# A change to a kernel

A Trainium2 kernel in raw Bass. Each change is traced through the code before it is run; then its result is given, and at the end why.

## The inputs

From the reference program:

~~~python
kernel_name = 'mk_prb_d1_jaxref_r8_5e9536'
~~~

The reference program's inputs, by name, type and shape:

~~~text
L0_attn_x: float32 [8, 512, 256]
L0_attn_W_cq: float32 [256, 128]
L0_attn_q_scale: float32 [128]
L0_attn_W_dq_nope: float32 [128, 2048]
L0_attn_W_dq_rope: float32 [128, 1024]
L0_attn_W_ckv: float32 [256, 64]
L0_attn_kv_scale: float32 [64]
L0_attn_W_dk_nope: float32 [64, 2048]
L0_attn_W_dv: float32 [64, 2048]
L0_attn_W_krope: float32 [256, 64]
L0_attn_W_o: float32 [2048, 256]
L0_ffn_gate_w: float32 [256, 32]
L0_ffn_wg: float32 [32, 256, 96]
L0_ffn_wu: float32 [32, 256, 96]
L0_ffn_wd: float32 [32, 96, 256]
L0_ffn_sg: float32 [256, 192]
L0_ffn_su: float32 [256, 192]
L0_ffn_sd: float32 [192, 256]
~~~

## The kernel

This version passes the check below. Parts that the changes do not touch are left out, as marked.

~~~python
from contextlib import ExitStack
import concourse.bass as bass
from concourse import mybir
F32 = mybir.dt.float32
F32R = mybir.dt.float32r
BF16 = mybir.dt.bfloat16
I32 = mybir.dt.int32
U8 = mybir.dt.uint8
ALU = mybir.AluOpType
ACT = mybir.ActivationFunctionType
AX = mybir.AxisListType
P = 128
B, S, H = 8, 512, 256
TT = S // P
KC = H // P
NH, NOPE, ROPE, VD = 16, 128, 64, 128
# ... lines 17 to 23 left out
HB = B // 2
# ... lines 25 to 37 left out
PT_AT = [0, 512, 1024, 896]
PT_W = 1280
# ... lines 40 to 45 stand in the diff
    if dve is not None:
        dve.wait_ge(hi_sem, hi_value)
        dve.tensor_tensor(lo, src, hi.bitcast(F32), ALU.subtract).then_inc(lo_sem, 1)
def product3(pe, out, lhs, rhs, first, last, **kw):
    (lh, ll), (rh, rl) = lhs, rhs
    pe.matmul(out, lh, rh, start=first, stop=False, **kw)
    pe.matmul(out, lh, rl, start=False, stop=False, **kw)
    return pe.matmul(out, ll, rh, start=False, stop=last, **kw)
def build(nc, x, wc, wqr, nopeT, dkT, dvT, wo, qscale, kvscale, rope, route_row, tile_no, wgu, wd, sgu, sd, out):
    with ExitStack() as top:
        def sem(name):
            return top.enter_context(nc.semaphore(name))
        def dram(name, shape, dt=F32):
            return nc.dram_tensor(name, shape, dt, kind="Internal").ap()
        xn_dram = dram("xn_dram", (NT, P, H))
# ... lines 61 to 67 stand in the diff
        sorted_y = dram("sorted_y", (NTILE * P, H))
        tile_expert = dram("tile_expert", (2, GSORT), U8)
        def sb(name, shape, dt=F32):
            return top.enter_context(nc.sbuf_tensor(name, shape, dt))
# ... lines 72 to 77 left out
        mask = sb("mask_add", [P, S])
        done = HeadsDone(sem)
        owner_stored = sem("owner_stored")
        ps = top.enter_context(nc.psum_tensor("ps", [P, 8, 512], F32))
        with ExitStack() as ctx:
            attention(nc, ctx, sem, x, wc, wqr, nopeT, dkT, dvT, wo, qscale, kvscale, rope, route_row, tile_no, sgu, sd,
                      xn_dram, base_dram, nqt_dram, nkv_dram, kt_dram, wq_dram, wvo_dram, sorted_x, tile_expert,
                      comb, slot_of, slot_top, slot_no, ident, owner, owner_stored, mask, done, ps)
        with ExitStack() as ctx:
            last = LastHeads(nc, ctx, sem)
            experts(nc, sem, last, rope, nqt_dram, kt_dram, nkv_dram, wq_dram, wvo_dram, done,
                    wgu, wd, sorted_x, sorted_y, tile_expert, base_dram,
                    comb, slot_of, slot_top, slot_no, ident, owner_stored, ps, out)
            heads_last(nc, ctx, sem, last, mask, nqt_dram, nkv_dram, base_dram, sorted_y,
                       slot_no, ident, done, ps, out)
def attention(nc, ctx, sem, x, wc, wqr, nopeT, dkT, dvT, wo, qscale, kvscale, rope, route_row, tile_no, sgu, sd,
              xn_dram, base_dram, nqt_dram, nkv_dram, kt_dram, wq_dram, wvo_dram, sorted_x, tile_expert,
              comb, slot_of, slot_top, slot_no, ident, owner, owner_stored, mask, done, ps):
    def sb(name, shape, dt=F32):
# ... lines 97 to 103 stand in the diff
    nkv = [sb(f"f_nkv{i}", [P, TT, KVR]) for i in range(2)]
    x_res = sb("f_x_res", [P, TT, H])
# ... lines 106 to 118 left out
    earlier = latents(nc.sbuf_tensor("earlier", [P, P], BF16))
# ... lines 120 to 122 left out
    loaded = sem("weights_loaded")
# ... lines 124 to 131 left out
    with ExitStack() as pctx:
# ... lines 133 to 143 left out
        with nc.Block() as block:
            @block.sync
            def _(sp):
# ... lines 147 to 152 left out
                for dst, src in ((wc_sb, wc), (rope_sb, rope), (sgu_sb, sgu), (sd_sb, sd)):
                    sp.dma_start(dst[:], src).then_inc(loaded, 16)
                sp.dma_start(kvs_bc[:], kvscale.rearrange("(a r) -> a r", a=1).to_broadcast([P, KVR]))\
                  .then_inc(loaded, 16)
                sp.dma_start(route_c[:], route_row.to_broadcast([P, NSTEP + NE * NE])).then_inc(loaded, 16)
                sp.dma_start(tile_c[:], tile_no).then_inc(loaded, 16)
# ... lines 159 to 164 left out
                sp.wait_ge(loaded, 7 * 16)
            @block.gpsimd
            def _(pool):
# ... lines 168 to 181 left out
            def _(pe):
# ... lines 183 to 193 left out
            def _(act):
# ... lines 195 to 199 left out
            def _(dve):
# ... lines 201 to 210 left out
    with lctx:
        project(nc, lctx, sem, x_t, x_in, x_loaded, XBUF, wc_sb, sgu_sb, sd_sb, kvs_bc, kt_s, rope_sb, minus_half, ident, comb, ps,
                xn_dram, base_dram, nqt_dram, nkv_dram, kt_dram, tile_expert, zeros, zero_part, zeros_stored, EARLY,
                route_c, tile_c, earlier, every, slot_of, slot_top, slot_no, owner, owner_stored, nqt, nkv, x_res, done)
    heads_first(nc, ctx, sem, nqt, nkv, x_res, wq_s, wvo_s, kt_s, rope_sb, ident, mask, ps,
                nqt_dram, nkv_dram, wq_dram, wvo_dram, base_dram, xn_dram, sorted_x, slot_no, zeros, done)
def project(nc, ctx, sem, x_t, x_in, x_loaded, XBUF, wc_sb, sgu_sb, sd_sb, kvs_bc, kt_s, rope_sb, minus_half, ident, comb, ps,
            xn_dram, base_dram, nqt_dram, nkv_dram, kt_dram, tile_expert, zeros, zero_part, zeros_stored, EARLY,
            route_c, tile_c, earlier, every, slot_of, slot_top, slot_no, owner, owner_stored, f_nqt, f_nkv, x_res, done):
    def sb(name, shape, dt=F32):
        return ctx.enter_context(nc.sbuf_tensor(name, shape, dt))
# ... lines 222 to 227 left out
    xnt = [sb(f"xnt{i}", [P, KC, S]) for i in range(2)]
# ... lines 229 to 240 left out
    kb = sb("kb", [P, TT, ROPE])
# ... lines 242 to 247 stand in the diff
    top8 = sb("top8", [P, TT, 8])
# ... lines 249 to 263 left out
    turn_ps = ps[:, 0, :]
    at_ps = [ps[0:k, 1, first:first + P] for first, k in CHUNKS]
# ... lines 266 to 272 stand in the diff
    gu_ready, silu_done, act_ready = sem("sh_gu_ready"), sem("sh_silu"), sem("sh_act_ready")
# ... lines 274 to 280 left out
    kt_stored, owner_turned, owner_ready = sem("kt_stored"), sem("owner_turned"), sem("owner_ready")
# ... lines 282 to 294 left out
    with nc.Block() as block:
        @block.sync
        def _(sp):
# ... lines 298 to 305 left out
            def store_latents(i):
# ... lines 307 to 313 stand in the diff
                    store_latents(i - 1)
# ... lines 315 to 325 left out
            for i in range(B):
# ... lines 327 to 333 stand in the diff
                sp.dma_start(f_nkv[i][:], nkv_dram[0]).then_inc(done.nkv_loaded[i], 16)
            sp.dma_start(x_res[:], base_t[0]).then_inc(done.xres_loaded, 16)
# ... lines 336 to 343 left out
        def _(pool):
# ... lines 345 to 357 left out
        def _(pe):
# ... lines 359 to 451 left out
        def _(act):
            def tokens_copy(i, kc):
                act.wait_ge(xt_ready, KC * i + kc + 1)
                act.activation(xnt[i % 2][:, kc, :], turn_ps, ACT.Copy).then_inc(xt_copied, 1)
            def first():
                for kc in range(KC):
                    tokens_copy(0, kc)
# ... lines 459 to 465 stand in the diff
                for k, (first, w) in enumerate(((0, QR), (CKV, KVR))):
# ... lines 467 to 471 left out
            def turned(i, t):
                act.wait_ge(at_ready, TT * i + t + 1)
                for c, (_, k) in enumerate(CHUNKS):
                    ins = act.activation(at[0:k, c, :], at_ps[c], ACT.Copy)
                ins.then_inc(at_copied, 1)
            def body(i, j):
# ... lines 478 to 498 left out
                act.activation(nqt[:, 0, :], turn_ps, ACT.Copy).then_inc(nk_hi, 1)
                act.wait_ge(kp_ready, i + 1)
                act.wait_ge(nkv_stored, 16 * i + 16)
                act.activation(nkv[:], kp[:, :, 0:KVR], ACT.Copy).then_inc(nkv_ready, 1)
# ... lines 503 to 506 left out
        def _(dve):
# ... lines 508 to 521 left out
            def layer_norm_apply(i):
# ... lines 523 to 526 left out
                for t in range(TT):
                    dve.tensor_scalar(xn[:, t, :], x_in[i % XBUF][:, t, :], mv[i % 2][:, t, 0:1], rstd[:, t:t + 1],
                                      ALU.subtract, ALU.mult).then_inc(xn_ready, 1)
# ... lines 530 to 541 left out
            def latents(i):
# ... lines 543 to 552 left out
                dve.wait_ge(kp_parts, i + 1)
                dve.tensor_tensor(kp[:, :, KVR:P], ka[:], kb[:], ALU.add)
# ... lines 555 to 561 stand in the diff
                ins.then_inc(gate_chain, 1)
                dve.wait_ge(gate_chain, 1 + GATE_CHAIN * i + step)
# ... lines 564 to 666 left out
class HeadsDone:
    def __init__(self, sem):
        self.nqt_loaded = [sem(f"nqt_loaded{i}") for i in range(2)]
        self.nkv_loaded = [sem(f"nkv_loaded{i}") for i in range(2)]
# ... lines 671 to 676 stand in the diff
        self.lat_hi, self.lat_lo = sem("lat_hi"), sem("lat_lo")
        self.acc_ready, self.res_added, self.res_stored = sem("acc_ready"), sem("res_added"), sem("res_stored")
def heads_first(nc, ctx, sem, nqt, nkv, x_res, wq_s, wvo_s, kt_s, rope_sb, ident, mask, ps,
                nqt_dram, nkv_dram, wq_dram, wvo_dram, base_dram, xn_dram, sorted_x, slot_no, zeros, done):
    def sb(name, shape, dt=F32):
        return ctx.enter_context(nc.sbuf_tensor(name, shape, dt))
# ... lines 683 to 689 left out
    carrier = sb("f_carrier", [P, ROWS])
# ... lines 691 to 697 stand in the diff
    spread = sb("f_spread", [P, 2, TT, 2, KVR])
    one = sb("f_one", [P, 1])
    prob = sb("f_prob", [P, 2, TT, S])
    pt = sb("f_pt", [P, 2, PT_ALL])
    lat = sb("f_lat", [P, 2, S])
    lat_s = [sb("f_lat_hi", [P, NP_, S], F32R), sb("f_lat_lo", [P, NP_, S], F32R)]
    q_ps = ps[:, 0:2, :].rearrange("p b (t h c) -> p (b t) h c", t=2, h=2)
    qt_ps = [ps[:, 0, :], ps[:, 1, :]]
# ... lines 706 to 708 left out
    norms = pt[:, :, PT_W:PT_ALL]
# ... lines 710 to 716 stand in the diff
    lat_hi, lat_lo = done.lat_hi, done.lat_lo
    acc_ready, res_added, res_stored = done.acc_ready, done.res_added, done.res_stored
# ... lines 719 to 727 left out
    class Batches:
        def __init__(self, now, last, following):
            self.now, self.last, self.following = now, last, following
        def back(self, g, lag):
            if 0 <= g - lag < NH:
                return self.now, g - lag
            return None if g >= NH + lag or self.last is None else (self.last, g - lag + NH)
# ... lines 735 to 738 left out
        def piece(self, g):
            p, par = divmod(g, 2)
            if par == 0 and p in (QUART - 2, QUART - 1) and self.last is not None:
                return self.last, 1, p - QUART + 2
            if par == 0 and p in (NP_ - 2, NP_ - 1):
                return self.now, 0, p - NP_ + 2
            return None
# ... lines 746 to 759 left out
    with nc.Block() as block:
        @block.sync
        def _(sp):
# ... lines 763 to 765 left out
            def during(b):
                sp.wait_ge(q_ready, NP_ * b + QUART)
                sp.dma_start(nqt[0][:].bitcast(F32), nqt_dram[b + 1]).then_inc(nqt_loaded[0], 16)
# ... lines 769 to 771 left out
                sp.dma_start(nqt[1][:].bitcast(F32), nqt_dram[b + 1]).then_inc(nqt_loaded[1], 16)
# ... lines 773 to 795 left out
        def _(pool):
# ... lines 797 to 806 left out
            def latent_lo(b, q):
                pool.wait_ge(lat_hi, NP_ * b + q + 1)
                pool.tensor_tensor(lat_s[1][:, q, :], lat[:, q % 2, :], lat_s[0][:, q, :].bitcast(F32),
                                   ALU.subtract).then_inc(lat_lo, 1)
# ... lines 811 to 831 left out
        def _(pe):
# ... lines 833 to 838 stand in the diff
                    if t == 2 and after_piece is not None:
                        pe.wait_ge(res_added, after_piece)
                    mm = product3(pe, q_ps[:, t], [nqt[p // QUART][:, i, t * P:(t + 1) * P] for i in range(2)],
# ... lines 842 to 844 left out
            def queries_turn(b, p):
                pe.wait_ge(q_abs, NP_ * b + p + 1)
                pe.wait_ge(q_done, NP_ * b + p + 1)
                for i in range(2):
                    for t in range(TT):
                        mm = pe.transpose(qt_ps[i][:, t * P:(t + 1) * P], qp[:, t, i, :], ident[:])
                    mm.then_inc(qt_ready, 1)
            def scores(b, g, k):
                qt = Q_ORDER[k]
                if k == 0:
                    pe.wait_ge(qt_lo, NH * b + g + 1)
                if not (isinstance(b, int) and unit(b, g, k) < 2):
# ... lines 857 to 864 stand in the diff
                    if not (isinstance(b, int) and b == 0 and g == 0):
# ... lines 866 to 876 left out
                if now is not None:
                    b, g = now
                    for qt in range(TT):
                        pe.wait_ge(exp_done, unit(b, g, Q_ORDER.index(qt)) + 1)
                        for kt in range(qt + 1):
                            at = PT_AT[kt] + (qt - kt) * P
                            mm = pe.transpose(pt_ps[:, at:at + P], prob[:, g % 2, qt, kt * P:(kt + 1) * P], ident[:])
                if now is not None or before is not None:
                    mm.then_inc(pt_ready, 1)
            def values(b, p):
# ... lines 887 to 893 left out
                for kt in range(TT):
                    w = S - kt * P
                    for par in range(2):
                        mm = pe.matmul(o_ps[par * KVR:(par + 1) * KVR, kt * P:S], nkv[half][:, kt, :],
                                       pt[:, par, PT_AT[kt]:PT_AT[kt] + w], start=kt == 0, stop=kt == TT - 1,
                                       skip_group_check=True)
                mm.then_inc(pv_ready, 1)
            def piece(b, rnd, tp, bank_free):
                bank_free()
                pe.wait_ge(lat_lo, NP_ * b + QUART * (rnd + 1))
                for t in range(2):
                    for q in range(QUART * rnd, QUART * (rnd + 1)):
                        rows = slice((2 * tp + t) * P, (2 * tp + t + 1) * P)
                        mm = product3(pe, acc_ps[:, t, :], [a[:, q, rows] for a in lat_s],
                                      [w[:, q, :] for w in wvo_s], t == 0 and q % QUART == 0,
                                      t == 1 and q % QUART == QUART - 1, skip_group_check=True)
                mm.then_inc(acc_ready, 1)
            def step(bt, g):
# ... lines 912 to 918 stand in the diff
                    queries(*bt.next_pair(p), 4 * todo[0] + 2 * todo[1] + todo[2] + 1 if todo else None)
# ... lines 920 to 934 left out
            for tp in range(2):
                piece(HB - 1, 1, tp, lambda: pe.wait_ge(res_added, 4 * (HB - 1) + 2 + tp))
        @block.scalar
        def _(act):
            def queries_latent(b, p):
                act.wait_ge(q_ready, NP_ * b + p + 1)
# ... lines 941 to 947 stand in the diff
                i = g % 2
                act.wait_ge(max_ready, unit(b, g, k) + 1)
                act.activation(prob[:, i, qt, 0:w], prob[:, i, qt, 0:w], ACT.Exp, bias=negmax[:, i, qt:qt + 1],
                               scale=-1.0, accum_out=rowsum[:, g // 2 % 2, i, qt:qt + 1]).then_inc(exp_done, 1)
            def turned(now, before):
# ... lines 953 to 956 left out
                lo, hi = 512 if now is not None else PT_W, PT_W if before is None else PT_ALL
                if before is not None and not (isinstance(b, int) and NH * b + g < 4):
                    act.wait_ge(lat_normed, NP_ * b + g // 2 - 1)
                act.activation(pt[:, g % 2, lo:hi], pt_ps[:, lo:hi], ACT.Copy).then_inc(pt_act, 1)
            def latent_hi(b, q):
                act.wait_ge(lat_normed, NP_ * b + q + 1)
                act.activation(lat_s[0][:, q, :], lat[:, q % 2, :], ACT.Copy).then_inc(lat_hi, 1)
            def step(bt, g):
                p, par = divmod(g, 2)
                nxt = bt.next_pair(p)
                if g < NH and par == 0:
                    t = TILES * bt.now + p
                    if t >= ROWS:
# ... lines 970 to 977 stand in the diff
                    queries_latent(*nxt)
# ... lines 979 to 985 left out
                turned(bt.back(g, 1), bt.back(g, 3))
# ... lines 987 to 994 stand in the diff
            def queries_rope(b, p):
# ... lines 996 to 1002 left out
                dve.wait_ge(q_rope, NP_ * b + p + 1)
# ... lines 1004 to 1011 stand in the diff
                w = (qt + 1) * P
                dve.wait_ge(s_ready, unit(b, g, k) + 1)
                at = TT * (g % 2) + k
                dve.memset(carry[:, at:at + 1], 0.0)
                dve.tensor_tensor_reduce(prob[:, i, qt, 0:w], s_ps[k % 2][:, 0:w], mask[:, S - w:S], -1.0, -MASKED,
                                         ALU.add, ALU.min, negmax[:, i, qt:qt + 1]).then_inc(max_ready, 1)
# ... lines 1018 to 1040 left out
            def step(bt, g):
                p, par = divmod(g, 2)
                nxt = bt.next_pair(p)
# ... lines 1044 to 1060 left out
                if nxt and par == 0:
                    queries_rope(*nxt)
# ... lines 1063 to 1073 left out
def heads_last(nc, ctx, sem, last, mask, nqt_dram, nkv_dram, base_dram, sorted_y,
               slot_no, ident, done, ps, out):
    def sb(name, shape, dt=F32):
        return ctx.enter_context(nc.sbuf_tensor(name, shape, dt))
# ... lines 1078 to 1082 left out
    wq_s, wvo_s, rope_sb, kt, nqt, nkv, share = last.wq, last.wvo, last.rope, last.kt, last.nqt, last.nkv, last.share
# ... lines 1084 to 1086 left out
    carrier = sb("l_carrier", [P, 2])
# ... lines 1088 to 1094 stand in the diff
    spread = sb("l_spread", [P, 2, TT, 2, KVR])
    one = sb("l_one", [P, 1])
    prob = sb("l_prob", [P, 2, TT, S])
    pt = sb("l_pt", [P, 2, PT_ALL])
    lat = sb("l_lat", [P, 2, S])
    lat_s = [sb("l_lat_hi", [P, NP_, S], F32R), sb("l_lat_lo", [P, NP_, S], F32R)]
    q_ps = ps[:, 0:2, :].rearrange("p b (t h c) -> p (b t) h c", t=2, h=2)
    qt_ps = [ps[:, 0, :], ps[:, 1, :]]
    s_ps = [ps[:, 2, :], ps[:, 3, :]]
    pt_ps = ps[:, 4:7, :].rearrange("p b n -> p (b n)")
    o_ps = ps[:, 7, :]
    norms = pt[:, :, PT_W:PT_ALL]
# ... lines 1107 to 1113 stand in the diff
    lat_hi, lat_lo = done.lat_hi, done.lat_lo
    acc_ready, res_added, res_stored = done.acc_ready, done.res_added, done.res_stored
# ... lines 1116 to 1126 left out
    class Batches:
        def __init__(self, now, last, following):
            self.now, self.last, self.following = now, last, following
        def back(self, g, lag):
            if 0 <= g - lag < NH:
                return self.now, g - lag
            return None if g >= NH + lag or self.last is None else (self.last, g - lag + NH)
# ... lines 1134 to 1140 left out
        def to_merge(self, g):
            if g == QUART - 1 and self.last is not None:
                return self.last
            return self.now if g == NH + QUART - 1 else None
        def piece(self, g):
            p, par = divmod(g, 2)
            if par == 0 and p in (QUART - 2, QUART - 1) and self.last is not None:
                return self.last, 1, p - QUART + 2
            if par == 0 and p in (NP_ - 2, NP_ - 1):
                return self.now, 0, p - NP_ + 2
            return None
# ... lines 1152 to 1167 left out
    with nc.Block() as block:
        @block.sync
        def _(sp):
# ... lines 1171 to 1176 left out
            def during(b):
                sp.wait_ge(q_ready, NP_ * b + QUART)
                sp.dma_start(nqt[0][:].bitcast(F32), nqt_dram[b + 1]).then_inc(nqt_loaded[0], 16)
# ... lines 1180 to 1182 left out
                sp.dma_start(nqt[1][:].bitcast(F32), nqt_dram[b + 1]).then_inc(nqt_loaded[1], 16)
# ... lines 1184 to 1194 left out
        def _(pool):
# ... lines 1196 to 1202 left out
            def latent_lo(b, q):
                pool.wait_ge(lat_hi, NP_ * b + q + 1)
                pool.tensor_tensor(lat_s[1][:, q, :], lat[:, q % 2, :], lat_s[0][:, q, :].bitcast(F32),
                                   ALU.subtract).then_inc(lat_lo, 1)
# ... lines 1207 to 1226 left out
        def _(pe):
# ... lines 1228 to 1233 stand in the diff
                    pe.wait_ge(last.loaded, 16 * last.LOADS)
                for t in range(TT):
                    if t == 2 and after_piece is not None:
                        pe.wait_ge(res_added, after_piece)
                    mm = product3(pe, q_ps[:, t], [nqt[p // QUART][:, i, t * P:(t + 1) * P] for i in range(2)],
# ... lines 1239 to 1241 left out
            def queries_turn(b, p):
                pe.wait_ge(q_abs, NP_ * b + p + 1)
                pe.wait_ge(q_done, NP_ * b + p + 1)
                for i in range(2):
                    for t in range(TT):
                        mm = pe.transpose(qt_ps[i][:, t * P:(t + 1) * P], qp[:, t, i, :], ident[:])
                    mm.then_inc(qt_ready, 1)
            def scores(b, g, k):
                qt = Q_ORDER[k]
                if k == 0:
                    pe.wait_ge(qt_lo, NH * b + g + 1)
                if not (isinstance(b, int) and unit(b, g, k) < 2):
# ... lines 1254 to 1261 stand in the diff
                    if not (b == HB and g == 0):
# ... lines 1263 to 1273 left out
                if now is not None:
                    b, g = now
                    for qt in range(TT):
                        pe.wait_ge(exp_done, unit(b, g, Q_ORDER.index(qt)) + 1)
                        for kt in range(qt + 1):
                            at = PT_AT[kt] + (qt - kt) * P
                            mm = pe.transpose(pt_ps[:, at:at + P], prob[:, g % 2, qt, kt * P:(kt + 1) * P], ident[:])
                if now is not None or before is not None:
                    mm.then_inc(pt_ready, 1)
            def values(b, p):
# ... lines 1284 to 1290 left out
                for kt in range(TT):
                    w = S - kt * P
                    for par in range(2):
                        mm = pe.matmul(o_ps[par * KVR:(par + 1) * KVR, kt * P:S], nkv[half][:, kt, :],
                                       pt[:, par, PT_AT[kt]:PT_AT[kt] + w], start=kt == 0, stop=kt == TT - 1,
                                       skip_group_check=True)
                mm.then_inc(pv_ready, 1)
            def piece(b, rnd, tp, bank_free):
                bank_free()
                pe.wait_ge(lat_lo, NP_ * b + QUART * (rnd + 1))
                for t in range(2):
                    for q in range(QUART * rnd, QUART * (rnd + 1)):
                        rows = slice((2 * tp + t) * P, (2 * tp + t + 1) * P)
                        mm = product3(pe, acc_ps[:, t, :], [a[:, q, rows] for a in lat_s],
                                      [w[:, q, :] for w in wvo_s], t == 0 and q % QUART == 0,
                                      t == 1 and q % QUART == QUART - 1, skip_group_check=True)
                mm.then_inc(acc_ready, 1)
            def step(bt, g):
# ... lines 1309 to 1315 stand in the diff
                    queries(*bt.next_pair(p), 4 * todo[0] + 2 * todo[1] + todo[2] + 1 if todo else None)
# ... lines 1317 to 1331 left out
            for tp in range(2):
                piece(B - 1, 1, tp, lambda: pe.wait_ge(res_added, 4 * (B - 1) + 2 + tp))
        @block.scalar
        def _(act):
# ... lines 1336 to 1343 left out
            def queries_latent(b, p):
                act.wait_ge(q_ready, NP_ * b + p + 1)
# ... lines 1346 to 1352 stand in the diff
                i = g % 2
                act.wait_ge(max_ready, unit(b, g, k) + 1)
                act.activation(prob[:, i, qt, 0:w], prob[:, i, qt, 0:w], ACT.Exp, bias=negmax[:, i, qt:qt + 1],
                               scale=-1.0, accum_out=rowsum[:, g // 2 % 2, i, qt:qt + 1]).then_inc(exp_done, 1)
            def turned(now, before):
# ... lines 1358 to 1361 left out
                lo, hi = 512 if now is not None else PT_W, PT_W if before is None else PT_ALL
                if before is not None and not (isinstance(b, int) and NH * b + g < 4):
                    act.wait_ge(lat_normed, NP_ * b + g // 2 - 1)
                act.activation(pt[:, g % 2, lo:hi], pt_ps[:, lo:hi], ACT.Copy).then_inc(pt_act, 1)
            def latent_hi(b, q):
                act.wait_ge(lat_normed, NP_ * b + q + 1)
                act.activation(lat_s[0][:, q, :], lat[:, q % 2, :], ACT.Copy).then_inc(lat_hi, 1)
            def step(bt, g):
                p, par = divmod(g, 2)
                nxt = bt.next_pair(p)
# ... lines 1372 to 1374 left out
                c = bt.gathered_tile(g, 2 * PACE + 1)
# ... lines 1376 to 1383 stand in the diff
                    queries_latent(*nxt)
# ... lines 1385 to 1391 left out
                turned(bt.back(g, 1), bt.back(g, 3))
# ... lines 1393 to 1400 stand in the diff
            def queries_rope(b, p):
# ... lines 1402 to 1410 left out
            def add_row(c, par, n, k):
# ... lines 1412 to 1417 left out
                dve.scalar_tensor_tensor(total[par][:], rows[par][:, k, :], share[:, c, k:k + 1],
# ... lines 1419 to 1426 stand in the diff
                w = (qt + 1) * P
                dve.wait_ge(s_ready, unit(b, g, k) + 1)
                at = TT * (g % 2) + k
                dve.memset(carry[:, at:at + 1], 0.0)
                dve.tensor_tensor_reduce(prob[:, i, qt, 0:w], s_ps[k % 2][:, 0:w], mask[:, S - w:S], -1.0, -MASKED,
                                         ALU.add, ALU.min, negmax[:, i, qt:qt + 1]).then_inc(max_ready, 1)
# ... lines 1433 to 1466 left out
            def step(bt, g):
                p, par = divmod(g, 2)
                nxt = bt.next_pair(p)
# ... lines 1470 to 1483 left out
                if nxt and par == 1:
                    queries_lo(*nxt, 0)
                    queries_lo(*nxt, 1)
# ... lines 1487 to 1493 left out
                if nxt and par == 0:
                    queries_rope(*nxt)
# ... lines 1496 to 1501 left out
            dve.wait_ge(last.loaded, 16 * last.LOADS)
# ... lines 1503 to 1508 left out
class LastHeads:
    def __init__(self, nc, ctx, sem):
        def sb(name, shape, dt=F32):
            return ctx.enter_context(nc.sbuf_tensor(name, shape, dt))
        self.wq = [sb("l_wq_hi_h", [P, NH, P], F32R), sb("l_wq_lo_h", [P, NH, P], F32R)]
# ... lines 1514 to 1525 stand in the diff
        for k in range(2):
# ... lines 1527 to 1533 stand in the diff
    def find_shares(self, dve, c, comb, slot_of, slot_top):
        t = GATHERED[c]
# ... lines 1536 to 1538 left out
def experts(nc, sem, last, rope, nqt_dram, kt_dram, nkv_dram, wq_dram, wvo_dram, done,
            wgu, wd, sorted_x, sorted_y, tile_expert, base_dram,
            comb, slot_of, slot_top, slot_no, ident, owner_stored, ps, out):
    with ExitStack() as ctx:
        combine = Combine(nc, ctx, sem, base_dram, sorted_y[0:GSORT * P], comb, slot_of, slot_top, slot_no, out)
        sorted_tiles(nc, ctx, sem, last, rope, nqt_dram, kt_dram, nkv_dram, wq_dram, wvo_dram, done, comb, slot_of, slot_top,
                     combine, wgu, wd, sorted_x, sorted_y, tile_expert, owner_stored, ident, ps)
class Combine:
    def __init__(self, nc, ctx, sem, base_dram, sorted_y, comb, slot_of, slot_top, slot_no, out):
        def sb(name, shape, dt=F32):
            return ctx.enter_context(nc.sbuf_tensor(f"{name}_b", shape, dt))
# ... lines 1550 to 1566 left out
    def load_base(self, sp, m, par=0):
        sp.wait_ge(self.s["summed"], TOPK * m + (TOPK + 1 - TOPK * self.nbuf))
        sp.dma_start(self.base[par][:], self.base_dram[m]).then_inc(self.base_loaded[par], 16)
    def store(self, sp, m, par=0):
# ... lines 1571 to 1596 left out
    def add(self, dve, m, k, before=None, par=0):
        before = m if before is None else before
# ... lines 1599 to 1605 left out
        last = (self.base if k == 0 else self.sum)[par]
        dve.wait_ge(self.s["summed"], TOPK * m + TOPK + k)
        dve.scalar_tensor_tensor(self.sum[par][:], self.rows[par][u][:, place, :], self.share[:, k:k + 1],
                                 last[:], ALU.mult, ALU.add).then_inc(self.s["summed"], 1)
        if place == 0 and not (isinstance(m, int) and m + self.nbuf >= NT):
            self.copy_indices(dve, m + self.nbuf, u, par)
def sorted_tiles(nc, ctx, sem, last, rope, nqt_dram, kt_dram, nkv_dram, wq_dram, wvo_dram, done, comb, slot_of, slot_top,
                 combine, wgu, wd, sorted_x, sorted_y, tile_expert, owner_stored, ident, ps):
    def sb(name, shape, dt=F32):
        return ctx.enter_context(nc.sbuf_tensor(name, shape, dt))
# ... lines 1616 to 1660 left out
    with nc.Block() as block:
        @block.sync
        def _(sp):
# ... lines 1664 to 1699 left out
        def _(pool):
# ... lines 1701 to 1708 left out
        def _(pe):
            pe.wait_ge(expert_loaded, 16)
            words = expert_row[:].bitcast(I32)
            def steps(i, js):
                read = {}
# ... lines 1714 to 1761 left out
        def _(act):
# ... lines 1763 to 1785 left out
        def _(dve):
# ... lines 1787 to 1860 left out
~~~

## The check

Each version is built for the chip and then run in the instruction-level simulator with its race detector on. The run must end, and the outputs must be finite and agree with the reference within bounds. A version can fail by a data race, a semaphore race, a deadlock, NaN or inf, wrong values, a read of memory that it has not written, or a refusal by the build. The simulator fills memory that was never written with NaN and refuses most reads of bytes that still belong to an earlier tile.

## Change 1, to the kernel above

~~~diff
--- before.py
+++ after.py
@@ -40,6 +40,7 @@
 NORM_W = 2 * P
 PT_ALL = PT_W + NORM_W
 Q_ORDER = [3, 2, 1, 0]
+SMALL = S // 2
 def split(dve, act, hi, lo, src, hi_sem, hi_value, lo_sem, hi_inc=1):
     if act is not None:
         act.activation(hi, src, ACT.Copy).then_inc(hi_sem, hi_inc)
@@ -61,7 +62,7 @@
         base_dram = dram("base_dram", (NT, P, H))
         nqt_dram = dram("nqt_dram", (B, P, 2, S))
         nkv_dram = dram("nkv_dram", (B, P, TT, KVR))
-        kt_dram = dram("kt_dram", (B - HB, P, 2, S))
+        kt_dram = dram("kt_dram", (B - HB, P, 2, S)), dram("ktf_dram", (B - HB, P, SMALL))
         wq_dram = dram("wq_dram", (2, P, NH, P))
         wvo_dram = dram("wvo_dram", (2, P, NP_, H))
         sorted_x = dram("sorted_x", (NTILE * P, H))
@@ -97,7 +98,7 @@
         return ctx.enter_context(nc.sbuf_tensor(name, shape, dt))
     wq_s = [sb("wq_hi", [P, NH, P], F32R), sb("wq_lo", [P, NH, P], F32R)]
     wvo_s = [sb("wvo_hi", [P, NP_, H], F32R), sb("wvo_lo", [P, NP_, H], F32R)]
-    kt_s = [sb("kt_hi", [P, HB, S], F32R), sb("kt_lo", [P, HB, S], F32R)]
+    kt_s = [sb("kt_hi", [P, HB, S], F32R), sb("kt_lo", [P, HB, S], F32R), sb("kt_f", [P, HB, SMALL])]
     rope_sb = sb("rope_sb", [P, 2, TT, 2, ROPE])
     minus_half = sb("minus_half", [P, 2 * TT])
     nqt = [sb(f"f_nqt{i}", [P, 2, S], F32R) for i in range(2)]
@@ -242,6 +243,7 @@
     nkv = sb("nkv_out", [P, TT, KVR])
     nqt = sb("nqt_out", [P, 2, S], F32R)
     kt_out = sb("kt_out", [P, 2, S], F32R)
+    ktf_out = sb("ktf_out", [P, SMALL])
     expg = sb("expg", [P, TT, NE])
     gate = sb("gate", [P, TT, NE])
     score = sb("score", [P, TT, NE + 2])
@@ -266,7 +268,7 @@
     gu_ps, out_ps = ps[:, 6, 0:2 * FSH], ps[:, 7, 0:H]
     owner_ps = ps[0:2, 3, 0:P]
     def keys(i):
-        return (kt_s[0][:, i, :], kt_s[1][:, i, :]) if i < HB else (kt_out[:, 0, :], kt_out[:, 1, :])
+        return [k[:, i, :] for k in kt_s] if i < HB else (kt_out[:, 0, :], kt_out[:, 1, :], ktf_out[:])
     var_ready, rstd_ready, xn_ready = sem("var_ready"), sem("rstd_ready"), sem("xn_ready")
     norm_chain, gate_chain = sem("norm_chain"), sem("gate_chain")
     xt_ready, xt_copied = sem("xt_ready"), sem("xt_copied")
@@ -307,7 +309,8 @@
                 sp.wait_ge(nk_lo, 2 * i + 2)
                 sp.dma_start(nqt_dram[i], nqt[:].bitcast(F32)).then_inc(nq_stored, 16)
                 if i >= HB:
-                    sp.dma_start(kt_dram[i - HB], kt_out[:].bitcast(F32)).then_inc(kt_stored, 16)
+                    sp.dma_start(kt_dram[0][i - HB], kt_out[:].bitcast(F32)).then_inc(kt_stored, 16)
+                    sp.dma_start(kt_dram[1][i - HB], ktf_out[:]).then_inc(kt_stored, 16)
             def body(i, j):
                 if i > 0:
                     store_base(i - 1)
@@ -327,7 +330,7 @@
                 body(i, i + 1 if i + 1 < B else None)
             store_base(B - 1)
             store_latents(B - 1)
-            sp.wait_ge(kt_stored, 16 * (B - HB))
+            sp.wait_ge(kt_stored, 32 * (B - HB))
             for i in range(2):
                 sp.dma_start(f_nqt[i][:].bitcast(F32), nqt_dram[0]).then_inc(done.nqt_loaded[i], 16)
             for i in range(2):
@@ -459,7 +462,8 @@
             def keys_hi(i):
                 act.wait_ge(nk_ready, 2 * i + 2)
                 if i > HB:
-                    act.wait_ge(kt_stored, 16 * (i - HB))
+                    act.wait_ge(kt_stored, 32 * (i - HB))
+                act.activation(keys(i)[2], turn_ps[:, 0:SMALL], ACT.Copy)
                 act.activation(keys(i)[0], turn_ps, ACT.Copy).then_inc(nk_hi, 1)
             def squares(i, t):
                 act.wait_ge(c_ready, TT * i + t + 1)
@@ -555,7 +559,7 @@
                 dve.tensor_tensor(kp[:, :, 0:KVR], tkv[:], kvs_bc[:].unsqueeze(1).to_broadcast([P, TT, KVR]),
                                   ALU.mult).then_inc(kp_ready, 1)
             def latents_lo(i, k):
-                hi, lo = (nqt[:, 0, :], nqt[:, 1, :]) if k == 0 else keys(i)
+                hi, lo = (nqt[:, 0, :], nqt[:, 1, :]) if k == 0 else keys(i)[0:2]
                 dve.wait_ge(nk_hi, 2 * i + k + 1)
                 dve.tensor_tensor(lo, turn_ps, hi.bitcast(F32), ALU.subtract).then_inc(nk_lo, 1)
             def gate_chained(i, step, ins):
@@ -671,6 +675,7 @@
         self.xres_loaded = sem("xres_loaded")
         self.q_ready, self.q_abs, self.q_rope, self.q_done = sem("q_ready"), sem("q_abs"), sem("q_rope"), sem("q_done")
         self.qt_ready, self.qt_hi, self.qt_lo = sem("qt_ready"), sem("qt_hi"), sem("qt_lo")
+        self.qt_copied = sem("qt_copied")
         self.s_ready, self.max_ready, self.exp_done = sem("s_ready"), sem("max_ready"), sem("exp_done")
         self.rinv_ready, self.spread_ready = sem("rinv_ready"), sem("spread_ready")
         self.pt_dve, self.pv_ready, self.lat_normed = sem("pt_dve"), sem("pv_ready"), sem("lat_normed")
@@ -691,7 +696,8 @@
     qp = sb("f_qp", [P, TT, 2, P])
     qa = sb("f_qa", [P, TT, 2, ROPE])
     qb = sb("f_qb", [P, TT, 2, ROPE])
-    qt_s = [[[sb(f"f_qt{i}{j}_{k}", [P, S], F32R) for k in ("hi", "lo")] for j in range(2)] for i in range(2)]
+    qt_s = [[[sb(f"f_qt{i}{j}_{k}", [P, SMALL], F32R) for k in ("hi", "lo")] for j in range(2)] for i in range(2)]
+    qt_f = [[sb(f"f_qt{i}{j}", [P, SMALL]) for j in range(2)] for i in range(2)]
     negmax = sb("f_negmax", [P, 2, TT])
     rowsum = sb("f_rowsum", [P, 2, 2, TT])
     rinv = sb("f_rinv", [P, 2, 2, TT])
@@ -710,7 +716,7 @@
     acc_ps = ps[:, 1, :].rearrange("p (t n) -> p t n", t=2)
     nqt_loaded, nkv_loaded, xres_loaded = done.nqt_loaded, done.nkv_loaded, done.xres_loaded
     q_ready, q_abs, q_rope, q_done = done.q_ready, done.q_abs, done.q_rope, done.q_done
-    qt_ready, qt_hi, qt_lo = done.qt_ready, done.qt_hi, done.qt_lo
+    qt_ready, qt_hi, qt_lo, qt_copied = done.qt_ready, done.qt_hi, done.qt_lo, done.qt_copied
     s_ready, max_ready, exp_done = done.s_ready, done.max_ready, done.exp_done
     rinv_ready, spread_ready = done.rinv_ready, done.spread_ready
     pt_dve, pv_ready, lat_normed = done.pt_dve, done.pv_ready, done.lat_normed
@@ -833,6 +839,7 @@
             def queries(b, p, after_piece=None):
                 if not (isinstance(b, int) and b == 0 and p == 0):
                     pe.wait_ge(qt_lo, NH * b + 2 * p)
+                    pe.wait_ge(qt_copied, NH * b + 2 * p)
                 if p % QUART == 0:
                     pe.wait_ge(nqt_loaded[p // QUART], 16 * b + 16)
                 for t in range(TT):
@@ -857,8 +864,14 @@
                     pe.wait_ge(max_ready, unit(b, g, k) - 1)
                 w = (qt + 1) * P
                 s = s_ps[k % 2]
-                product3(pe, s[:, 0:w], [a[:, qt * P:w] for a in qt_s[g // 2 % 2][g % 2]],
-                         [a[:, b, 0:w] for a in kt_s], True, True).then_inc(s_ready, 1)
+                if w > SMALL:
+                    mm = product3(pe, s[:, 0:w], [a[:, qt * P - SMALL:w - SMALL] for a in qt_s[g // 2 % 2][g % 2]],
+                                  [a[:, b, 0:w] for a in kt_s[0:2]], True, True)
+                else:
+                    pe.wait_ge(qt_copied, NH * b + g + 1)
+                    mm = pe.matmul(s[:, 0:w], qt_f[g // 2 % 2][g % 2][:, qt * P:w],
+                                   kt_s[2][:, b, 0:w], start=True, stop=True)
+                mm.then_inc(s_ready, 1)
             def turn(now, before):
                 if now is not None:
                     b, g = now
@@ -912,7 +925,10 @@
                 p, par = divmod(g, 2)
                 todo = bt.piece(g)
                 if todo:
-                    piece(*todo, lambda: pe.wait_ge(qt_lo, NH * bt.now + 2 * p + 2))
+                    def read():
+                        pe.wait_ge(qt_lo, NH * bt.now + 2 * p + 2)
+                        pe.wait_ge(qt_copied, NH * bt.now + 2 * p + 2)
+                    piece(*todo, read)
                 if g < NH:
                     scores(bt.now, g, 0)
                 if par == 0 and bt.next_pair(p):
@@ -941,7 +957,10 @@
                 act.activation(qp[:, :, :, 0:KVR], q_ps[:, :, :, 0:KVR], ACT.Copy).then_inc(q_abs, 1)
             def queries_hi(b, p, i):
                 act.wait_ge(qt_ready, NH * b + 2 * p + i + 1)
-                act.activation(qt_s[p % 2][i][0][:], qt_ps[i], ACT.Copy).then_inc(qt_hi, 1)
+                act.activation(qt_s[p % 2][i][0][:], qt_ps[i][:, SMALL:S], ACT.Copy).then_inc(qt_hi, 1)
+            def queries_copy(b, p, i):
+                act.wait_ge(qt_ready, NH * b + 2 * p + i + 1)
+                act.activation(qt_f[p % 2][i][:], qt_ps[i][:, 0:SMALL], ACT.Copy).then_inc(qt_copied, 1)
             def exps(b, g, k):
                 qt = Q_ORDER[k]
                 w = (qt + 1) * P
@@ -970,8 +989,9 @@
                         act.wait_ge(scattered[t % ROWS], 16 * TOPK * (t // ROWS))
                     act.dma_start(xn_row[t % ROWS][:], xn_dram[t]).then_inc(row_loaded[t % ROWS], 16)
                 if nxt and par == 1:
-                    queries_hi(*nxt, 0)
-                    queries_hi(*nxt, 1)
+                    for i in range(2):
+                        queries_hi(*nxt, i)
+                        queries_copy(*nxt, i)
                 if g < NH:
                     exps(bt.now, g, 0)
                 if nxt and par == 0:
@@ -987,8 +1007,9 @@
                 if g < NH:
                     exps(bt.now, g, 3)
             queries_latent(0, 0)
-            queries_hi(0, 0, 0)
-            queries_hi(0, 0, 1)
+            for i in range(2):
+                queries_hi(0, 0, i)
+                queries_copy(0, 0, i)
             pipeline(step)(act)
         @block.vector
         def _(dve):
@@ -1004,8 +1025,9 @@
                 dve.tensor_tensor(qp[:, :, :, KVR:P], qa[:], qb[:], ALU.add).then_inc(q_done, 1)
             def queries_lo(b, p, i):
                 dve.wait_ge(qt_hi, NH * b + 2 * p + i + 1)
+                dve.wait_ge(qt_copied, NH * b + 2 * p + i + 1)
                 hi, lo = qt_s[p % 2][i]
-                dve.tensor_tensor(lo[:], qt_ps[i], hi[:].bitcast(F32), ALU.subtract).then_inc(qt_lo, 1)
+                dve.tensor_tensor(lo[:], qt_ps[i][:, SMALL:S], hi[:].bitcast(F32), ALU.subtract).then_inc(qt_lo, 1)
             def maxima(b, g, k):
                 qt = Q_ORDER[k]
                 i = g % 2
@@ -1088,7 +1110,8 @@
     qp = sb("l_qp", [P, TT, 2, P])
     qa = sb("l_qa", [P, TT, 2, ROPE])
     qb = sb("l_qb", [P, TT, 2, ROPE])
-    qt_s = [[[sb(f"l_qt{i}{j}_{k}", [P, S], F32R) for k in ("hi", "lo")] for j in range(2)] for i in range(2)]
+    qt_s = [[[sb(f"l_qt{i}{j}_{k}", [P, SMALL], F32R) for k in ("hi", "lo")] for j in range(2)] for i in range(2)]
+    qt_f = [[sb(f"l_qt{i}{j}", [P, SMALL]) for j in range(2)] for i in range(2)]
     negmax = sb("l_negmax", [P, 2, TT])
     rowsum = sb("l_rowsum", [P, 2, 2, TT])
     rinv = sb("l_rinv", [P, 2, 2, TT])
@@ -1107,7 +1130,7 @@
     acc_ps = ps[:, 1, :].rearrange("p (t n) -> p t n", t=2)
     nqt_loaded, nkv_loaded, xres_loaded = done.nqt_loaded, done.nkv_loaded, done.xres_loaded
     q_ready, q_abs, q_rope, q_done = done.q_ready, done.q_abs, done.q_rope, done.q_done
-    qt_ready, qt_hi, qt_lo = done.qt_ready, done.qt_hi, done.qt_lo
+    qt_ready, qt_hi, qt_lo, qt_copied = done.qt_ready, done.qt_hi, done.qt_lo, done.qt_copied
     s_ready, max_ready, exp_done = done.s_ready, done.max_ready, done.exp_done
     rinv_ready, spread_ready = done.rinv_ready, done.spread_ready
     pt_dve, pv_ready, lat_normed = done.pt_dve, done.pv_ready, done.lat_normed
@@ -1228,6 +1251,7 @@
             def queries(b, p, after_piece=None):
                 if not (isinstance(b, int) and b == 0 and p == 0):
                     pe.wait_ge(qt_lo, NH * b + 2 * p)
+                    pe.wait_ge(qt_copied, NH * b + 2 * p)
                 if p % QUART == 0:
                     pe.wait_ge(nqt_loaded[p // QUART], 16 * b + 16)
                 if b == HB and p == 0:
@@ -1254,8 +1278,14 @@
                     pe.wait_ge(max_ready, unit(b, g, k) - 1)
                 w = (qt + 1) * P
                 s = s_ps[k % 2]
-                product3(pe, s[:, 0:w], [a[:, qt * P:w] for a in qt_s[g // 2 % 2][g % 2]],
-                         [kt[b - HB][:, i, 0:w] for i in range(2)], True, True).then_inc(s_ready, 1)
+                if w > SMALL:
+                    mm = product3(pe, s[:, 0:w], [a[:, qt * P - SMALL:w - SMALL] for a in qt_s[g // 2 % 2][g % 2]],
+                                  [kt[b - HB][:, i, 0:w] for i in range(2)], True, True)
+                else:
+                    pe.wait_ge(qt_copied, NH * b + g + 1)
+                    mm = pe.matmul(s[:, 0:w], qt_f[g // 2 % 2][g % 2][:, qt * P:w],
+                                   last.kt_f[b - HB][:, 0:w], start=True, stop=True)
+                mm.then_inc(s_ready, 1)
             def turn(now, before):
                 if now is not None:
                     b, g = now
@@ -1309,7 +1339,10 @@
                 p, par = divmod(g, 2)
                 todo = bt.piece(g)
                 if todo:
-                    piece(*todo, lambda: pe.wait_ge(qt_lo, NH * bt.now + 2 * p + 2))
+                    def read():
+                        pe.wait_ge(qt_lo, NH * bt.now + 2 * p + 2)
+                        pe.wait_ge(qt_copied, NH * bt.now + 2 * p + 2)
+                    piece(*todo, read)
                 if g < NH:
                     scores(bt.now, g, 0)
                 if par == 0 and bt.next_pair(p):
@@ -1346,7 +1379,10 @@
                 act.activation(qp[:, :, :, 0:KVR], q_ps[:, :, :, 0:KVR], ACT.Copy).then_inc(q_abs, 1)
             def queries_hi(b, p, i):
                 act.wait_ge(qt_ready, NH * b + 2 * p + i + 1)
-                act.activation(qt_s[p % 2][i][0][:], qt_ps[i], ACT.Copy).then_inc(qt_hi, 1)
+                act.activation(qt_s[p % 2][i][0][:], qt_ps[i][:, SMALL:S], ACT.Copy).then_inc(qt_hi, 1)
+            def queries_copy(b, p, i):
+                act.wait_ge(qt_ready, NH * b + 2 * p + i + 1)
+                act.activation(qt_f[p % 2][i][:], qt_ps[i][:, 0:SMALL], ACT.Copy).then_inc(qt_copied, 1)
             def exps(b, g, k):
                 qt = Q_ORDER[k]
                 w = (qt + 1) * P
@@ -1376,8 +1412,9 @@
                 if c is not None:
                     keep_total(c, c % 2)
                 if nxt and par == 1:
-                    queries_hi(*nxt, 0)
-                    queries_hi(*nxt, 1)
+                    for i in range(2):
+                        queries_hi(*nxt, i)
+                        queries_copy(*nxt, i)
                 if g < NH:
                     exps(bt.now, g, 0)
                 if nxt and par == 0:
@@ -1393,8 +1430,9 @@
                 if g < NH:
                     exps(bt.now, g, 3)
             queries_latent(HB, 0)
-            queries_hi(HB, 0, 0)
-            queries_hi(HB, 0, 1)
+            for i in range(2):
+                queries_hi(HB, 0, i)
+                queries_copy(HB, 0, i)
             pipeline(step)(act)
         @block.vector
         def _(dve):
@@ -1419,8 +1457,9 @@
                                          (base if k == 0 else total)[par][:], ALU.mult, ALU.add).then_inc(totalled, 1)
             def queries_lo(b, p, i):
                 dve.wait_ge(qt_hi, NH * b + 2 * p + i + 1)
+                dve.wait_ge(qt_copied, NH * b + 2 * p + i + 1)
                 hi, lo = qt_s[p % 2][i]
-                dve.tensor_tensor(lo[:], qt_ps[i], hi[:].bitcast(F32), ALU.subtract).then_inc(qt_lo, 1)
+                dve.tensor_tensor(lo[:], qt_ps[i][:, SMALL:S], hi[:].bitcast(F32), ALU.subtract).then_inc(qt_lo, 1)
             def maxima(b, g, k):
                 qt = Q_ORDER[k]
                 i = g % 2
@@ -1514,12 +1553,13 @@
         self.wvo = [sb("l_wvo_hi_h", [P, NP_, H], F32R), sb("l_wvo_lo_h", [P, NP_, H], F32R)]
         self.rope = sb("l_rope_h", [P, TT, 2, ROPE])
         self.kt = [sb(f"l_kt{i}", [P, 2, S], F32R) for i in range(B - HB)]
+        self.kt_f = [sb(f"l_ktf{i}", [P, SMALL]) for i in range(B - HB)]
         self.nqt = [sb(f"l_nqt{i}", [P, 2, S], F32R) for i in range(2)]
         self.nkv = [sb(f"l_nkv{i}", [P, TT, KVR]) for i in range(2)]
         self.share = sb("l_share", [P, len(GATHERED), TOPK])
         self.found = sb("l_found", [P, TOPK, NE])
         self.loaded = sem("l_weights_loaded")
-        self.LOADS = 2 + 2 + 1 + B - HB
+        self.LOADS = 2 + 2 + 1 + 2 * (B - HB)
     def load(self, sp, rope, nqt_dram, kt_dram, nkv_dram, wq_dram, wvo_dram, done):
         for k in range(2):
             sp.dma_start(self.wq[k][:].bitcast(F32), wq_dram[k]).then_inc(self.loaded, 16)
@@ -1527,7 +1567,8 @@
             sp.dma_start(self.wvo[k][:].bitcast(F32), wvo_dram[k]).then_inc(self.loaded, 16)
         sp.dma_start(self.rope[:], rope[:, 0]).then_inc(self.loaded, 16)
         for b in range(B - HB):
-            sp.dma_start(self.kt[b][:].bitcast(F32), kt_dram[b]).then_inc(self.loaded, 16)
+            sp.dma_start(self.kt[b][:].bitcast(F32), kt_dram[0][b]).then_inc(self.loaded, 16)
+            sp.dma_start(self.kt_f[b][:], kt_dram[1][b]).then_inc(self.loaded, 16)
         for i in range(2):
             sp.dma_start(self.nqt[i][:].bitcast(F32), nqt_dram[HB]).then_inc(done.nqt_loaded[i], 16)
             sp.dma_start(self.nkv[i][:], nkv_dram[HB]).then_inc(done.nkv_loaded[i], 16)
~~~

### Trace

1. Hunks in order.
- `SMALL = S // 2` is 256.
- `kt_dram` becomes a pair of DRAM tensors; the second is (4, P, 256).
- `kt_s` gains `kt_f` [P, 4, 256] F32; `project` gains `ktf_out` [P, 256].
- `keys(i)` returns three views; `store_latents` issues a second DMA on `kt_stored`; its waits go from 16 to 32 per batch.
- `keys_hi` adds an ACT copy of `turn_ps[:, 0:SMALL]` (bank 0); `latents_lo` takes `keys(i)[0:2]`.
- `HeadsDone` gains `qt_copied`.
- Both head phases: `qt_s` shrinks to 256 columns, `qt_f` is new, `scores` has an F32 branch, `queries_copy` is added on ACT, and `queries`, `read` and `queries_lo` wait on `qt_copied`.
- `LastHeads` gains `kt_f`, a larger `LOADS`, and four more loads.

2. `kt_dram`. The printed uses are `kt_dram[0][i - HB]` and `kt_dram[1][i - HB]` in the store, and `kt_dram[0][b]` and `kt_dram[1][b]` in the load. Shapes are [P, 2, 512] and [P, 256] on both sides. Elsewhere the name is only passed on in the printed calls. The call of `load` lies in the omitted lines of `sorted_tiles`.

3. `keys(i)`. For i = 0, the list gives `kt_hi[:, 0, :]` and `kt_lo[:, 0, :]` at 512 wide, and `kt_f[:, 0, :]` at 256 wide. For i = 4..7 it is a tuple of three. Unpacking `keys(i)[0:2]` gives two values in either case. The new activation reads [P, 256] of PSUM and writes [P, 256] F32 of SBUF, legal for ScalarE.

4. Is the unsignalled activation into `keys(i)[2]` ordered before its readers? It sits directly before `act.activation(keys(i)[0], ...).then_inc(nk_hi, 1)`. The Trainium skill's PSUM page calls ScalarE's queue strict FIFO, and its semaphore increments fire on instruction completion, so the second copy's increment follows the first copy. DVE waits `nk_hi` >= 2i+2, then raises `nk_lo`; SP waits `nk_lo` >= 2i+2 before the `ktf_out` DMA. For i < 4 the readers are the scores in the later block. Does bank 0 see two engines at once? DVE's read waits on the later ACT copy, so the early one is already finished.

5. `kt_stored`. i = 4: no wait, two DMAs, count 32. `keys_hi(5)` waits 32 before it overwrites `kt_out` and `ktf_out`. Could DMAs of i = 5 help meet that 32? They need `nk_lo` >= 12, which follows `nk_hi` 12, which follows that very wait. So only the two earlier DMAs can supply 32. i = 7 waits 96; the end waits 32*4 = 128, and four batches supply 4*32 = 128. Data is therefore landed before the later load.

6. Score slices. `Q_ORDER` = [3, 2, 1, 0].
- qt = 3: w = 512, stationary columns 384-256 : 512-256 = 128:256, keys 0:512.
- qt = 2: w = 384, columns 0:128, keys 0:384.
- qt = 1: w = 256, not above 256, so `qt_f[:, 128:256]` and `kt_f` 0:256.
- qt = 0: w = 128, columns 0:128 and keys 0:128.

The hi/lo tiles hold `qt_ps[i][:, 256:512]`, and `qt_f` holds 0:256, which agrees. Key columns 0:256 in `kt_f` are the first half of `turn_ps`. All are in bounds, and every column read is written.

7. Is the F32 matmul legal and accurate? Both operands are F32, 128 partitions, output at most 256 fp32 in bank 2 or 3. `values` already shows an F32 by F32 pair, `nkv` and `pt`. The group is one matmul with `start=True, stop=True`. Values are unrounded copies, so precision should be no worse than the three-term split. `mm.then_inc(s_ready, 1)` raises once in either branch.

8. `qt_copied` counts. Each `queries_copy(b, p, i)` adds one. Head g = 2p+i of batch b is increment NH*b+g+1, since ACT runs i = 0 then i = 1. `scores` waits exactly that. Batch 0, p = 0: prologue gives 2; `queries(0, 1)` waits 2. Batch 3 ends at 64; `queries(4, 0)` waits 16*4 = 64, already met when heads_last begins. The last head, b = 7, g = 15, waits 128. Only ACT increments, in order, so no wait has alternative sources. The Batches machinery in omitted lines is shared with `qt_hi`, and each `queries_hi` call is paired with a `queries_copy`.

9. Bank conflicts on banks 0 and 1. ACT reads `qt_ps[i]` twice. DVE's `queries_lo` now waits both `qt_hi` and `qt_copied` at 2p+i+1, so it starts after both ACT reads of that bank. While DVE reads bank 0, ACT may read bank 1: different banks. PE rewrites banks 0 and 1 in `queries` after `qt_lo` and `qt_copied` at 2p, and writes bank 1 in `piece` after `read()`, which `bank_free()` calls at once with p = g // 2 of that step. All readers are covered.

10. WAR on `qt_f`: can ACT overwrite `qt_f[p % 2]` while PE still multiplies pair p-2? `queries_copy(b, p, i)` waits `qt_ready`, raised by the transposes of pair p. Those need `queries` of pair p, issued during pair p-1's even step (`par == 0 and bt.next_pair(p)`), after pair p-2's scores on PE. The TensorE page says matmuls complete in program order, so the reads are finished. For example, pair 2 is transposed during step 3, while heads 0 and 1 were scored in steps 0 and 1.

11. Deadlock. `queries_copy` waits the same `qt_ready` value as the `queries_hi` just before it, thus no new edge backwards. DVE waits an ACT instruction that needs nothing of DVE's later work; for i = 1, ACT needs only the second `qt_ready`. PE's `scores(g)` at k = 2 waits a copy that `qt_lo` at k = 0 already implies.

12. `LOADS` = 2+2+1+2*4 = 13. Loads printed: two `wq`, two `wvo`, one rope, four `kt`, four `kt_f` = 13. PE waits `16 * last.LOADS` = 208 before the first queries of HB, hence before reading `last.kt_f[0]`. `heads_last` has `last` as a parameter, so the name resolves.

13. Space per partition. `qt_s` drops from 8*2 KiB to 8*1 KiB and `qt_f` takes 4 KiB, saving 4 KiB. `kt_f` adds 4 KiB in each phase, so the head phases stay level. `project` grows by 5 KiB and `experts` by 4 KiB; their totals cannot be formed from the printed lines. One semaphore is added to the pool, whose use is likewise not fully visible.

14. Weighing. No printed line yields a race, stall or wrong slice. The riskiest new access is ACT's second read of `qt_ps` against DVE and PE, closed by `dve.wait_ge(qt_copied, NH * b + 2 * p + i + 1)` and the wait in `queries`. What remains is a refusal over SBUF space in `project` or `experts`, which stays possible only. The forecast is a pass.

Verdict before the run: it passes the check (chance of passing: 86 in 100).

### Result

The version passed the check. It also gave the right result on a Trainium2 chip.

## Why change 1 passed

A near version failed with a data race:

~~~text
PsumBankConflict: PSUM bank conflict (core 0): Activation READ(ps) and the earlier DVE READ(ps) both use PSUM bank 0, partitions 0-31, and nothing orders them: the earlier instruction is DVE instruction #493 and engine Activation is only synchronized with DVE instructions through #492.
Prior Instruction I-7793 : DVE TensorTensor wait:S[qt_hi]>=1 out=[dt.float32r@f_qt00_lo_set:[[256, 128], [1, 256]]] in=[dt.float32@ps_set+256:[[4096, 128], [1, 256]], dt.float32@f_qt00_hi_set:[[256, 128], [1, 256]]] op=AluOpType.subtract  update:S[qt_lo]++1
[cut]
~~~

From that version to this one (the hunks that bear on the fault; 3 others are left out):

~~~diff
--- before.py
+++ after.py
@@ -1009,8 +1008,7 @@
                     exps(bt.now, g, 3)
             queries_latent(0, 0)
-            queries_hi(0, 0, 0)
-            queries_hi(0, 0, 1)
-            queries_copy(0, 0, 0)
-            queries_copy(0, 0, 1)
+            for i in range(2):
+                queries_hi(0, 0, i)
+                queries_copy(0, 0, i)
             pipeline(step)(act)
         @block.vector
@@ -1028,4 +1026,5 @@
             def queries_lo(b, p, i):
                 dve.wait_ge(qt_hi, NH * b + 2 * p + i + 1)
+                dve.wait_ge(qt_copied, NH * b + 2 * p + i + 1)
                 hi, lo = qt_s[p % 2][i]
                 dve.tensor_tensor(lo[:], qt_ps[i][:, SMALL:S], hi[:].bitcast(F32), ALU.subtract).then_inc(qt_lo, 1)
@@ -1461,4 +1458,5 @@
             def queries_lo(b, p, i):
                 dve.wait_ge(qt_hi, NH * b + 2 * p + i + 1)
+                dve.wait_ge(qt_copied, NH * b + 2 * p + i + 1)
                 hi, lo = qt_s[p % 2][i]
                 dve.tensor_tensor(lo[:], qt_ps[i][:, SMALL:S], hi[:].bitcast(F32), ALU.subtract).then_inc(qt_lo, 1)
~~~

The weakest place is PSUM bank 0 or 1 just after the query transposes. ScalarE now reads `qt_ps[i]` twice, in `queries_hi` and `queries_copy`, and VectorE reads it in `queries_lo`. In the earlier kernel ScalarE read it once, and `qt_hi` from that copy ordered the VectorE read. Here `dve.wait_ge(qt_copied, NH * b + 2 * p + i + 1)` holds the subtraction until the second read has finished too.

The near version lacks that line in both `queries_lo`. Its message names bank 0 and the subtraction I-7793 with `wait:S[qt_hi]>=1`, the first of head 0 in `f_qt00`. The Activation read is not identified; it is likely `queries_copy(0, 0, 0)`, queued there after both `queries_hi` calls. Nothing ordered it with that subtraction.

The new loop order alone would not order them: the copy would still follow the `qt_hi` increment (not run). It only brings the copy forward.

The deciding rule is in the message and in the Trainium skill's PSUM page: two engines must not use one bank and quadrant unordered, two reads included. That page reports wrong data from colliding reads. PE's rewrites of the banks wait for `qt_lo` and `qt_copied` in `queries` and in `read()`.

The trace in hindsight. The forecast was right. Step 9 decided it: it followed both ScalarE reads against the VectorE read, and step 14 named the added wait that closes them. The recounted values hold: 128 for `kt_stored`, 208 for the loads, 128 for the last `qt_copied` wait, and 5 and 4 KiB of growth. Steps 2, 8, 10 and 13 rested partly on left-out lines: the call of `load`, `next_pair`, the place of the later `scores` calls, and the space and semaphore totals. The pass settles the doubt over space, since the build accepted the version, and shows that the F32 `matmul` agrees with the reference.

To carry over. When a second read of a PSUM bank is added on one engine behind the first, check that any other engine's read of that bank and quadrant that is to follow it is ordered behind the new read, for example by a wait for an increment of the new read, of a later compute instruction or of an explicit drain on that engine, and not only behind the older one.
